# A change to a kernel

A Trainium2 kernel in Tile for eight cores. Each change is traced through the code before it is run; then its result is given, and at the end why.

## The inputs

From the reference program:

~~~python
kernel_name = 'mk_audio_tower_d1_tok_audfeat1024_r4_3d0579'
~~~

The reference program's inputs, by name, type and shape, before any split over the cores:

~~~text
x: bfloat16 [32, 128, 375]
L0_tok_W: bfloat16 [256, 128]
L0_tok_b: bfloat16 [256]
L0_attn_wq: bfloat16 [256, 256]
L0_attn_bq: bfloat16 [256]
L0_attn_wk: bfloat16 [128, 256]
L0_attn_bk: bfloat16 [128]
L0_attn_wv: bfloat16 [128, 256]
L0_attn_bv: bfloat16 [128]
L0_attn_wo: bfloat16 [256, 256]
L0_attn_bo: bfloat16 [256]
L0_attn_ln_g: bfloat16 [256]
L0_attn_ln_b: bfloat16 [256]
L0_ffn_w_gate: bfloat16 [1024, 256]
L0_ffn_w_up: bfloat16 [1024, 256]
L0_ffn_w_down: bfloat16 [256, 1024]
~~~

## The kernel

This version passes the check below. Parts that the changes do not touch are left out, as marked.

~~~python
import numpy as np
import concourse.bass as bass
from concourse import mybir
from concourse.mybir import AluOpType as A, ActivationFunctionType as F, AxisListType as X
from concourse.libnrt import PhysicalAddress
from concourse.replica_groups import get_dma_mask_from_physical, logical_to_physical_core_id
BF = mybir.dt.bfloat16
FP = mybir.dt.float32
FR = mybir.dt.float32r
H = mybir.dt.float16
MAGIC = 1536.0
NB, C, T, D, INNER = 4, 128, 375, 256, 1024
P = 125
NH, HK = 16, 8
EPS = 1e-5
def input_shard_spec():
    return {"x": (("core_a", "core_b", "hbm"), None, None)}
class V:
    def __init__(self, cls):
        self.cls, self.slot, self.left, self.hist = cls, None, 0, []
    @property
    def t(self):
        return self.slot
class Const:
    cls = None
    def __init__(self, t):
        self.t, self.hist = t, []
class Op:
    __slots__ = ("eng", "dur", "fn", "deps", "succ", "bufs", "due", "ready", "wait", "start", "end", "n", "rel")
class Plan:
    LAT = {"PE": 0.2, "DMA": 0.0}
    def __init__(self):
        self.ops, self.slots, self.end = [], {}, {}
    def add(self, eng, dur, fn, r=(), w=(), due=None, alloc=(), rel=0.0):
        o = Op()
        o.rel = rel
        o.eng, o.dur, o.fn, o.deps, o.succ, o.due, o.n = eng, dur, fn, set(), [], due, len(self.ops)
        key = lambda k: k if isinstance(k, tuple) else (k, None)
        bufs = {}
        for k, wr in [(key(k), False) for k in r] + [(key(k), True) for k in w]:
            obj, sub = k
            for sub2, wr2, o2 in obj.hist:
                if (wr or wr2) and (sub is None or sub2 is None or sub == sub2) and o2 is not o:
                    o.deps.add(o2)
            if obj.cls is not None:
                bufs[id(obj)] = obj
        for k in alloc:
            bufs[id(k)] = k
        for k, wr in [(key(k), False) for k in r] + [(key(k), True) for k in w]:
            obj, sub = k
            if wr and sub is None:
                obj.hist = []
            obj.hist.append((sub, wr, o))
        o.bufs = list(bufs.values())
        for v in o.bufs:
            v.left += 1
        for d in o.deps:
            d.succ.append(o)
        self.ops.append(o)
        return o
    def lat(self, a, b):
        if a.eng == "PE":
            return 0.0 if b.eng == "PE" else 0.2
        return 0.13 if a.eng == b.eng else 0.17
    def order(self):
        far = 1e9
        for o in reversed(self.ops):
            d = far if o.due is None else o.due
            for x in o.succ:
                d = min(d, x.due - x.dur - self.lat(o, x) - SLACK)
            o.due = d
        free = {c: [(0.0, t) for t in ts] for c, ts in self.slots.items()}
        avail = {}
        clock = {}
        for o in self.ops:
            o.wait, o.ready = len(o.deps), o.rel
            if not o.wait:
                avail.setdefault(o.eng, []).append(o)
        done = []
        while len(done) < len(self.ops):
            best = None
            for eng, lst in avail.items():
                now = clock.get(eng, 0.0)
                cand = []
                for o in lst:
                    t = max(now, o.ready)
                    need = {}
                    for v in o.bufs:
                        if v.slot is None:
                            need[v.cls] = need.get(v.cls, 0) + 1
                    for c, m in need.items():
                        if len(free[c]) < m:
                            t = None
                            break
                        t = max(t, sorted(f[0] for f in free[c])[m - 1])
                    if t is not None:
                        cand.append((t, o.due, o.n, o))
                if cand:
                    t0 = min(c[0] for c in cand)
                    c = min((c for c in cand if c[0] <= t0 + 1e-6), key=lambda c: (c[1], c[2]))
                    for x in sorted(cand, key=lambda c: (c[1], c[2])):
                        if x[1] < c[1] - AHEAD and x[0] < c[0] + c[3].dur - 0.05:
                            c = x
                            break
                    if best is None or (c[0], c[1], c[2]) < best[:3]:
                        best = c
            assert best is not None, "plan stuck"
            t, _, _, o = best
            for v in o.bufs:
                if v.slot is None:
                    f = free[v.cls]
                    f.sort(key=lambda x: x[0])
                    ok = [x for x in f if x[0] <= t + 1e-6]
                    f.remove(ok[0])
                    v.slot = ok[0][1]
            o.start, o.end = t, t + o.dur
            clock[o.eng] = o.end
            avail[o.eng].remove(o)
            done.append(o)
            for v in o.bufs:
                v.left -= 1
                v.freed = max(getattr(v, "freed", 0.0), o.end)
                if v.left == 0:
                    free[v.cls].append((v.freed + 0.2, v.slot))
            for x in o.succ:
                x.ready = max(x.ready, o.end + self.lat(o, x))
                x.wait -= 1
                if x.wait == 0:
                    avail.setdefault(x.eng, []).append(x)
        self.span = max(o.end for o in done)
        return sorted(done, key=lambda o: (o.start, o.n))
PERIOD = 9.5
AHEAD = 1e9
SLACK = 0.3
FILL = 60
class K:
    def __init__(self, tc, ins, outs, ctx):
        self.tc, self.nc, self.ins, self.out = tc, tc.nc, ins, outs[0]
        pool = lambda name, **kw: ctx.enter_context(tc.tile_pool(name=name, bufs=1, **kw))
        self.cp = pool("const")
        self.pp = pool("ps", space=bass.MemoryType.PSUM)
        self.P = Plan()
        ps = [self.pp.tile([128, 512], FP, name=f"ps{i}") for i in range(8)]
        self.P.slots["s"] = ps[:3]
        self.P.slots["av"] = ps[3:4]
        self.P.slots["m"] = ps[4:]
        for cls, n, shape, dt in (
            ("E", 6, [P, 1004], BF), ("z", 4, [128, T], FR), ("h3", 4, [P, 3, D], H), ("xT", 2, [128, 2, T], H),
            ("wq16", 2, [128, 2048], H), ("o", 6, [P, D], FP), ("f3", 5, [P, 3, D], FP), ("hT", 3, [128, 6, P], H),
            ("jk", 2, [P, D], BF), ("p", 4, [P, INNER], FP), ("p16", 2, [P, INNER], H), ("pT", 2, [128, 8, P], H),
            ("st", 12, [P, 3, 6], FP), ("t", 90, [P, 6], FP),
        ):
            self.P.slots[cls] = [self.c(shape, dt, f"{cls}_{i}") for i in range(n)]
    def c(self, shape, dt, name):
        return self.cp.tile(shape, dt, name=name)
    def k(self, shape, dt, name):
        return Const(self.c(shape, dt, name))
    def pe(self, dur, fn, r, w, **kw):
        return self.P.add("PE", dur, fn, r, w, **kw)
    def act(self, cols, fn, r, w, aps=0, sb=False, **kw):
        return self.P.add("ACT", (0.093 if sb else 0.051) + cols * 0.00084 + 0.093 * aps, fn, r, w, **kw)
    def dve(self, cols, fn, r, w, aps=0, rate=1.0, **kw):
        return self.P.add("DVE", 0.067 + cols * 0.00105 * rate + 0.06 * aps, fn, r, w, **kw)
    def pool_ts(self, cols, fn, r, w, aps=0, **kw):
        return self.P.add("POOL", 0.14 + cols * 0.00084 + 0.09 * aps, fn, r, w, **kw)
    def pool_tt(self, cols, fn, r, w, **kw):
        return self.P.add("POOL", 0.1 + cols * 0.00195, fn, r, w, **kw)
    def dma(self, at, fn, w):
        return self.P.add("DMA" + str(len(self.P.ops)), at, fn, (), w)
    def load(self):
        nc, ins = self.nc, self.ins
        self.row, self.bc, self.nat, self.x = {}, {}, {}, []
        self.at = 2.2
        def ld(eng, dst, src, w):
            self.at += 0.15
            self.dma(self.at, lambda: eng.dma_start(out=dst, in_=src), [w])
        xv = ins["x"][:].rearrange("b c t -> c b t")
        self.x = [self.k([128, T], BF, f"x{b}") for b in range(NB)]
        def ldx(b):
            ld(nc.sync, self.x[b].t[:], xv[:, b, :], self.x[b])
        def nat(key, nm, n, w, eng):
            t = self.nat[key] = self.k([128, n, w], BF, "nat_" + key)
            t.shape = (128, n, w)
            ld(eng, t.t[:], ins[nm][:].rearrange("(j p) d -> p j d", p=128), t)
        def row(key, nm, n, eng):
            t = self.row[key] = self.k([1, n], BF, "row_" + key)
            ld(eng, t.t[:], ins[nm][:].unsqueeze(0), t)
        ldx(0)
        nat("t", "L0_tok_W", 2, 128, nc.scalar)
        eye = nc.inline_tensor(np.eye(128, dtype=np.float16))
        self.ident = self.k([128, 128], H, "ident")
        ld(nc.sync, self.ident.t[:], eye[:, :], self.ident)
        nat("q", "L0_attn_wq", 2, 256, nc.scalar)
        row("tb", "L0_tok_b", 256, nc.sync)
        nat("k", "L0_attn_wk", 1, 256, nc.sync)
        nat("v", "L0_attn_wv", 1, 256, nc.scalar)
        for key, nm, n in (("bo", "L0_attn_bo", 256), ("bq", "L0_attn_bq", 256), ("bk", "L0_attn_bk", 128), ("bv", "L0_attn_bv", 128)):
            row(key, nm, n, nc.sync)
        ldx(1)
        nat("o", "L0_attn_wo", 2, 256, nc.sync)
        nat("g", "L0_ffn_w_gate", 8, 256, nc.sync)
        nat("u", "L0_ffn_w_up", 8, 256, nc.sync)
        nat("d", "L0_ffn_w_down", 2, 1024, nc.sync)
        for key, nm in (("lg", "L0_attn_ln_g"), ("lb", "L0_attn_ln_b")):
            t = self.bc[key] = self.k([128, 256], BF, "bc_" + key)
            ld(nc.sync, t.t[:], ins[nm][:].partition_broadcast(128), t)
        ldx(2)
        ldx(3)
    def ms(self, shape, dt, name, val, sl=None):
        t = self.k(shape, dt, name)
        self.P.add("POOL", 0.1 + np.prod(shape[1:]) * 0.0004, lambda: self.nc.gpsimd.memset(t.t[:] if sl is None else sl(t.t), val), (), [t])
        return t
    def consts(self):
        nc = self.nc
        self.decay = self.k([128, 1], FP, "decay")
        self.dve(1, lambda: nc.vector.memset(self.decay.t[:], 0.9), (), [self.decay])
        warm = self.k([128, 512], BF, "warm")
        self.dve(512, lambda: nc.vector.memset(warm.t[:], 0.0), (), [warm], rate=0.3)
        fill = V("m")
        for i in range(FILL):
            self.pe(0.215, lambda: nc.tensor.matmul(fill.t[:], warm.t[:, :128], warm.t[:], start=True, stop=True), [warm], [fill])
        self.ones_f = self.ms([128, 128], FP, "ones_f", 1.0)
        self.idb = self.k([128, 128], BF, "identb")
        self.pool_ts(128, lambda: nc.gpsimd.tensor_copy(out=self.idb.t[:], in_=self.ident.t[:]), [self.ident], [self.idb])
        one = self.ms([1, T], FP, "ones_fp", 1.0)
        self.ones_row = self.k([1, T], FR, "ones_row")
        self.pool_ts(T, lambda: nc.gpsimd.tensor_copy(out=self.ones_row.t[:], in_=one.t[:]), [one], [self.ones_row])
        self.one1 = self.ms([1, 1], FP, "one1", 1.0)
        self.mhalf = self.ms([128, 3], FP, "mhalf", -0.5)
        self.wT = {"q": self.ms([128, 2, 512], H, "wT_q", 0.0)}
        self.bq0 = self.ms([1, 512], FP, "bq0", 0.0)
        for e in self.P.slots["E"]:
            self.P.add("POOL", 0.1, lambda e=e: nc.gpsimd.memset(e[:, 1000:], 0.0))
        self.v, self.q, self.kk = [], [], []
        for b in range(NB):
            self.v.append(self.ms([P, 3, HK, 17], BF, f"v{b}", 1.0, lambda t: t[:, :, :, 16:17]))
            self.q.append(self.k([128, 2, 2, T], H, f"q{b}"))
            self.kk.append(self.ms([128, 2, T + 3], H, f"kk{b}", 0.0, lambda t: t[:, :, T:]))
        self.R = [self.k([P, NH], FP, f"R{u}") for u in range(3 * NB)]
        self.fin = [self.k([P, 3, D], BF, f"fin{b}") for b in range(NB)]
        self.hb = [self.k([P, 3, D], FP, f"hb{b}") for b in range(NB)]
        self.sc = {}
    def prep_tok(self):
        nc = self.nc
        self.tokT, self.tokC = self.k([128, 256], FR, "tokT"), self.k([128, 256], FR, "tokC")
        w, b = self.nat["t"], V("m")
        def tr():
            for j in range(2):
                nc.tensor.transpose(b.t[:].bitcast(BF)[:, 128 * j:128 * j + 128], w.t[:, j, :], self.idb.t[:])
        ps = lambda: b.t[:].bitcast(BF)[:, :256]
        self.pe(0.25, tr, [w, self.idb], [b])
        st, mv = self.k([128, 6], FP, "tok_st"), self.k([128, 2], FP, "tok_mv")
        self.dve(256, lambda: nc.vector.bn_stats(st.t[:], ps()), [b], [st])
        self.dve(6, lambda: nc.vector.bn_aggr(mv.t[:], st.t[:]), [st], [mv])
        self.dve(256, lambda: nc.vector.tensor_scalar(self.tokC.t[:], ps(), mv.t[:, 0:1], None, A.subtract), [b, mv], [self.tokC], aps=1)
        self.act(256, lambda: nc.scalar.copy(out=self.tokT.t[:], in_=ps()), [b], [self.tokT])
        tb, bo = self.row["tb"], self.row["bo"]
        st2, mv2 = self.k([1, 6], FP, "tb_st"), self.k([1, 2], FP, "tb_mv")
        self.tbc, self.tbo, tbf = self.k([1, 256], FR, "tbc"), self.k([1, 256], FR, "tbo"), self.k([1, 256], FP, "tbf")
        self.dve(256, lambda: nc.vector.bn_stats(st2.t[:], tb.t[:]), [tb], [st2])
        self.dve(6, lambda: nc.vector.bn_aggr(mv2.t[:], st2.t[:]), [st2], [mv2])
        self.dve(256, lambda: nc.vector.tensor_scalar(self.tbc.t[:], tb.t[:], mv2.t[:, 0:1], 20.0, A.subtract, A.mult), [tb, mv2], [self.tbc], aps=1)
        self.pool_tt(256, lambda: nc.gpsimd.tensor_tensor(tbf.t[:], tb.t[:], bo.t[:], A.add), [tb, bo], [tbf])
        self.pool_ts(256, lambda: nc.gpsimd.tensor_scalar(self.tbo.t[:], tbf.t[:], 20.0, 0.0, A.mult, A.add), [tbf], [self.tbo])
    def prep_scale(self, k, act):
        nc = self.nc
        w = self.nat[k]
        n = w.shape[1] * w.shape[2]
        part, sc, inv, b = self.k([128, 1], FP, "part_" + k), self.k([128, 1], FP, "sc_" + k), self.k([128, 1], FP, "inv_" + k), V("m")
        if act:
            junk = V("wq16")
            self.act(n, lambda: nc.scalar.activation(junk.t[:, :n].bitcast(BF), w.t[:].rearrange("p a b -> p (a b)"), F.Abs, accum_out=part.t[:]), [w], [part, junk], sb=True)
        else:
            self.dve(n, lambda: nc.vector.tensor_reduce(part.t[:], w.t[:], axis=X.XY, op=A.add, apply_absolute_value=True), [w], [part])
        self.pe(0.25, lambda: nc.tensor.matmul(b.t[:, :1], self.ones_f.t[:], part.t[:], start=True, stop=True), [part, self.ones_f], [b])
        self.dve(1, lambda: nc.vector.tensor_scalar(sc.t[:], b.t[:, :1], 1.0 / (128 * n), 1e-5, A.mult, A.max), [b], [sc])
        self.dve(1, lambda: nc.vector.reciprocal(inv.t[:], sc.t[:]), [sc], [inv])
        self.sc[k] = (sc, inv)
    def prep_w(self, k, pool=False):
        nc = self.nc
        w = self.nat[k]
        n, cols = w.shape[1], w.shape[2]
        kc = cols // 128
        inv, t = self.sc[k][1], V("wq16")
        tv = lambda: t.t[:, :n * cols].rearrange("p (a b) -> p a b", a=n)
        if pool:
            self.pool_ts(n * cols, lambda: nc.gpsimd.tensor_scalar(tv(), w.t[:], inv.t[:], MAGIC, A.mult, A.add), [w, inv], [t], aps=1)
        else:
            self.dve(n * cols, lambda: nc.vector.tensor_scalar(tv(), w.t[:], inv.t[:], MAGIC, A.mult, A.add), [w, inv], [t], aps=1, rate=0.6)
        self.dve(n * cols, lambda: nc.vector.tensor_scalar(tv(), tv(), MAGIC + 1, MAGIC - 1, A.min, A.max), [t], [t], rate=0.3)
        if k != "q":
            self.wT[k] = self.k([128, 2, 256] if k == "k" else [128, kc, n * 128], H, "wT_" + k)
        wt = self.wT[k]
        todo = [(a, c) for c in range(kc) for a in range(n)]
        for g0 in range(0, len(todo), 8):
            self.prep_group(k, wt, t, tv, todo[g0:g0 + 8], g0, pool)
    def prep_group(self, k, wt, t, tv, grp, g0, pool):
        nc = self.nc
        b = V("m")
        ps = lambda: b.t[:].bitcast(H)
        m = len(grp) * 128
        def tr():
            for i, (a, c) in enumerate(grp):
                nc.tensor.transpose(ps()[:, 128 * i:128 * i + 128], tv()[:, a, 128 * c:128 * c + 128], self.ident.t[:])
        self.pe(0.1 * len(grp), tr, [t, self.ident], [b])
        if k == "k":
            def ev(c):
                return lambda: nc.vector.tensor_scalar(
                    wt.t[:, c, :].rearrange("p (h r e) -> p h r e", r=2, e=16),
                    ps()[:, 128 * c:128 * c + 128].rearrange("p (h e) -> p h e", e=16).unsqueeze(2).broadcast_to([128, 8, 2, 16]),
                    -MAGIC, None, A.add)
            for c in range(2):
                self.dve(256, ev(c), [b], [(wt, c)])
        elif k == "q":
            def ev(i, o, c):
                dst = wt.t[:, c, 256 * o:256 * o + 256].rearrange("p (g m z) -> p m g z", g=2, z=32)[:, :, :, :16]
                src = lambda: ps()[:, 128 * i:128 * i + 128].rearrange("p (m g e) -> p m g e", g=2, e=16)
                if i % 2:
                    self.act(128, lambda: nc.scalar.activation(dst, src(), F.Copy, bias=-MAGIC), [b], [(wt, i)])
                else:
                    self.dve(128, lambda: nc.vector.tensor_scalar(dst, src(), -MAGIC, None, A.add), [b], [(wt, i)])
            for i, (o, c) in enumerate(grp):
                ev(i, o, c)
        else:
            dst = wt.t[:].rearrange("p a b -> p (a b)")[:, g0 * 128:g0 * 128 + m]
            if pool:
                self.act(m, lambda: nc.scalar.activation(dst, ps()[:, :m], F.Copy, bias=-MAGIC), [b], [(wt, g0)])
            else:
                self.dve(m, lambda: nc.vector.tensor_scalar(dst, ps()[:, :m], -MAGIC, None, A.add), [b], [(wt, g0)], rate=0.5)
    def prep_bias(self):
        nc = self.nc
        self.bqr, self.bkr, self.bvr, self.qks = self.k([1, 512], FP, "bqr"), self.k([1, 256], FP, "bkr"), self.k([1, 128], FR, "bvr"), self.k([128, 1], FP, "qks")
        sc = self.sc
        def place(o):
            return lambda: nc.gpsimd.tensor_scalar(
                self.bq0.t[:, 256 * o:256 * o + 256].rearrange("p (g m z) -> p m g z", g=2, z=32)[:, :, :, :16],
                self.row["bq"].t[:, 128 * o:128 * o + 128].rearrange("p (m g e) -> p m g e", g=2, e=16), 1.0, 0.0, A.mult, A.add)
        for o in range(2):
            self.pool_ts(128, place(o), [self.row["bq"]], [self.bq0])
        self.pool_ts(512, lambda: nc.gpsimd.tensor_scalar(self.bqr.t[:], self.bq0.t[:], sc["q"][1].t[0:1, :], 0.0, A.mult, A.add), [self.bq0, sc["q"][1]], [self.bqr], aps=1)
        self.pool_ts(256, lambda: nc.gpsimd.tensor_scalar(
            self.bkr.t[:].rearrange("p (h r e) -> p h r e", r=2, e=16),
            self.row["bk"].t[:].rearrange("p (h e) -> p h e", e=16).unsqueeze(2).broadcast_to([1, 8, 2, 16]),
            sc["k"][1].t[0:1, :], 0.0, A.mult, A.add), [self.row["bk"], sc["k"][1]], [self.bkr], aps=1)
        self.pool_ts(128, lambda: nc.gpsimd.tensor_scalar(self.bvr.t[:], self.row["bv"].t[:], sc["v"][1].t[0:1, :], 0.0, A.mult, A.add), [self.row["bv"], sc["v"][1]], [self.bvr], aps=1)
        bank = V("m")
        self.bcol = self.k([128, 6], FP, "bcol")
        def cols():
            for j in range(6):
                src = self.bqr.t[:, 128 * j:128 * j + 128] if j < 4 else self.bkr.t[:, 128 * j - 512:128 * j - 384]
                nc.tensor.matmul(bank.t[:, j:j + 1], src, self.one1.t[:], start=True, stop=True)
        self.pe(0.4, cols, [self.bqr, self.bkr, self.one1], [bank])
        self.dve(6, lambda: nc.vector.tensor_copy(out=self.bcol.t[:], in_=bank.t[:, :6]), [bank], [self.bcol])
        self.dve(1, lambda: nc.vector.tensor_scalar(self.qks.t[:], sc["q"][0].t[:], sc["k"][0].t[:], 0.25, A.mult, A.mult), [sc["q"][0], sc["k"][0]], [self.qks], aps=1)
    def rsqrt(self, src, get, add, n):
        nc = self.nc
        t, s = V("t"), V("t")
        self.dve(n, lambda: nc.vector.tensor_scalar(t.t[:, :n], get(), add, None, A.add), [src], [t])
        self.P.add("POOL", 0.45 + 0.12 * n, lambda: nc.gpsimd.tensor_tensor(s.t[:, :n], t.t[:, :n], self.mhalf.t[:P, :n], A.pow), [t, self.mhalf], [s])
        return s
    def quant_scales(self, am, s, s_ap, n, f=1.0):
        nc = self.nc
        a, deq, rd, mult = V("t"), V("t"), V("t"), V("t")
        self.dve(n, lambda: nc.vector.scalar_tensor_tensor(a.t[:, :n], am.t[:, :n], f, s_ap(), A.mult, A.mult), [am, s], [a])
        self.dve(n, lambda: nc.vector.tensor_scalar(deq.t[:, :n], a.t[:, :n], 1e-5, 1.0 / 127, A.max, A.mult), [a], [deq])
        self.dve(n, lambda: nc.vector.reciprocal(rd.t[:, :n], deq.t[:, :n]), [deq], [rd])
        self.dve(n, lambda: nc.vector.scalar_tensor_tensor(mult.t[:, :n], rd.t[:, :n], f, s_ap(), A.mult, A.mult), [rd, s], [mult])
        return deq, mult
    def scaled(self, src, sc, n, f=1.0):
        nc = self.nc
        d = V("t")
        self.dve(n, lambda: nc.vector.tensor_scalar(d.t[:, :n], src.t[:, :n], sc.t[:P, :], f, A.mult, A.mult), [src, sc], [d], aps=1)
        return d
    def stage_a(self, b):
        nc = self.nc
        x, zf, zb, ends = self.x[b], V("z"), V("z"), V("t")
        xe = self.k([128, 2], FP, f"ends{b}")
        d = self.decay.t[:].broadcast_to([128, T])
        self.dve(2, lambda: nc.vector.tensor_scalar(xe.t[:], x.t[:, ::T - 1], 10.0, None, A.mult), [x], [xe])
        self.dve(T, lambda: nc.vector.tensor_tensor_scan(zf.t[:], d, x.t[:], xe.t[:, 0:1], A.mult, A.add), [x, xe, self.decay], [zf], rate=2.0)
        self.dve(T, lambda: nc.vector.tensor_tensor_scan(zb.t[:, ::-1], d, x.t[:, ::-1], xe.t[:, 1:2], A.mult, A.add), [x, xe, self.decay], [zb], rate=2.0)
        def tok(bank, c, w, brow):
            sl = slice(c, T, 3)
            def fn():
                dst = bank.t[:P, D * (c % 2):D * (c % 2) + D]
                nc.tensor.matmul(dst, zf.t[:, sl], w.t[:], start=True, stop=False)
                nc.tensor.matmul(dst, zb.t[:, sl], w.t[:], start=False, stop=False)
                nc.tensor.matmul(dst, self.ones_row.t[:, :P], brow.t[:], start=False, stop=True)
            self.pe(0.33, fn, [zf, zb, w, brow, self.ones_row], [(bank, c % 2)])
        hc = [V("m"), V("m")]
        hv = lambda c: hc[c // 2].t[:P, D * (c % 2):D * (c % 2) + D]
        st, mv, am = V("st"), V("st"), V("t")
        def stat(c):
            key = (hc[c // 2], c % 2)
            tok(hc[c // 2], c, self.tokC, self.tbc)
            self.dve(256, lambda: nc.vector.bn_stats(st.t[:, c, :], hv(c)), [key], [(st, c)])
            self.dve(6, lambda: nc.vector.bn_aggr(mv.t[:, c, 0:2], st.t[:, c, :]), [(st, c)], [(mv, c)])
            self.dve(256, lambda: nc.vector.tensor_reduce(am.t[:, c:c + 1], hv(c), axis=X.X, op=A.max, apply_absolute_value=True), [key], [(am, c)])
        for c in range(3):
            stat(c)
        s = self.rsqrt(mv, lambda: mv.t[:, :, 1], 400 * EPS * EPS / (1 + EPS), 3)
        deq, mult = self.quant_scales(am, s, lambda: s.t[:, :3], 3, (1 + EPS) ** -0.5)
        x16, xq, pt, xT = V("h3"), V("h3"), V("m"), V("xT")
        ptv = lambda: pt.t[:].bitcast(H).rearrange("p (k n) -> p k n", k=2)
        def quant(c):
            self.act(256, lambda: nc.scalar.activation(x16.t[:, c, :], hv(c), F.Copy, bias=MAGIC, scale=mult.t[:, c:c + 1]), [(hc[c // 2], c % 2), mult], [(x16, c)], aps=1)
            self.dve(256, lambda: nc.vector.tensor_scalar(xq.t[:, c, :], x16.t[:, c, :], -MAGIC, deq.t[:, c:c + 1], A.add, A.mult), [(x16, c), deq], [(xq, c)], aps=1, rate=0.26)
            def tr():
                for k in range(2):
                    nc.tensor.transpose(ptv()[:, k, P * c + c:P * c + c + P], xq.t[:, c, 128 * k:128 * k + 128], self.ident.t[:P, :P])
            self.pe(0.12, tr, [(xq, c), self.ident], [(pt, c)])
        for c in range(3):
            quant(c)
        self.dve(750, lambda: nc.vector.tensor_copy(
            out=xT.t[:].rearrange("p k (c t) -> p k c t", c=3),
            in_=ptv()[:, :, :378].rearrange("p k (c t) -> p k c t", c=3)[:, :, :, :P]), [pt], [xT], rate=0.5)
        def proj(w, j):
            ps = V("m")
            def fn():
                for k in range(2):
                    nc.tensor.matmul(ps.t[:, :T], w.t[:, k, 128 * j:128 * j + 128], xT.t[:, k, :], start=(k == 0), stop=(k == 1))
            self.pe(0.32, fn, [w, xT], [ps])
            return ps
        def kproj(o):
            ps = proj(self.wT["k"], o)
            self.dve(T, lambda: nc.vector.tensor_scalar(self.kk[b].t[:, o, :T], ps.t[:, :T], self.bcol.t[:, 4 + o:5 + o], self.qks.t[:], A.add, A.mult), [ps, self.qks, self.bcol], [(self.kk[b], o)], aps=2)
        def qproj(o, g):
            ps = proj(self.wT["q"], 2 * o + g)
            self.act(T, lambda: nc.scalar.activation(self.q[b].t[:, o, g, :], ps.t[:, :T], F.Identity, bias=self.bcol.t[:, 2 * o + g:2 * o + g + 1]), [ps, self.bcol], [(self.q[b], (o, g))], aps=1)
        for o in range(2):
            kproj(o)
            for g in range(2):
                qproj(o, g)
        pv = V("m")
        def vproj():
            for c in range(3):
                o = pv.t[:P, 128 * c:128 * c + 128]
                sl = slice(P * c, P * c + P)
                for k in range(2):
                    nc.tensor.matmul(o, xT.t[:, k, sl], self.wT["v"].t[:, k, :], start=(k == 0), stop=False)
                nc.tensor.matmul(o, self.ones_row.t[:, :P], self.bvr.t[:], start=False, stop=True)
        self.pe(0.65, vproj, [xT, self.wT["v"], self.bvr, self.ones_row], [pv])
        self.dve(384, lambda: nc.vector.tensor_scalar(self.v[b].t[:, :, :, 0:16], pv.t[:P, :384].rearrange("p (c h e) -> p c h e", c=3, e=16),
                                                      self.sc["v"][0].t[:P, :], None, A.mult), [pv, self.sc["v"][0]], [self.v[b]], aps=1)
        hb = [V("m"), V("m")]
        for c in range(3):
            tok(hb[c // 2], c, self.tokT, self.tbo)
        self.act(512, lambda: nc.scalar.activation(self.hb[b].t[:, 0:2, :], hb[0].t[:P, :].rearrange("p (c d) -> p c d", c=2), F.Copy, scale=0.05), [hb[0]], [(self.hb[b], 0)])
        self.act(256, lambda: nc.scalar.activation(self.hb[b].t[:, 2, :], hb[1].t[:P, :D], F.Copy, scale=0.05), [hb[1]], [(self.hb[b], 1)])
    def attn(self, u):
        nc = self.nc
        b, c = divmod(u, 3)
        q, kk, v = self.q[b], self.kk[b], self.v[b]
        av = V("av")
        nsl = slice(P * c, P * c + P)
        def scores(mp, j, e):
            sc = [V("s"), V("s")]
            def mm():
                for w in range(2):
                    o, s = divmod(2 * j + w, 3)
                    for i in range(2):
                        m = 2 * mp + i
                        r = slice(32 * m, 32 * m + 32)
                        nc.tensor.matmul(sc[i].t[:, 250 * w:250 * w + 250].rearrange("p (g n) -> p g n", g=2),
                                         kk.t[r, o, P * s:P * s + 128], q.t[r, o, :, nsl], start=True, stop=True)
            def ex(i):
                self.act(500, lambda: nc.scalar.activation(e.t[:, 500 * i:500 * i + 500], sc[i].t[:P, :500], F.Exp), [sc[i]], [(e, i)])
            os = sorted({(2 * j + w) // 3 for w in range(2)})
            self.pe(0.23, mm, [(kk, o) for o in os] + [(q, (o, g)) for o in os for g in range(2)], sc)
            for i in range(2):
                ex(i)
        def avs(mp, o, es):
            def mm():
                for i in range(2):
                    m = 2 * mp + i
                    for g in range(2):
                        h = 8 * o + 2 * m + g
                        for s in range(3):
                            jj = 3 * o + s
                            off = 500 * i + 250 * (jj % 2) + P * g
                            nc.tensor.matmul(av.t[:, 17 * h:17 * h + 17], es[jj // 2].t[:, off:off + 128], v.t[:, s, 4 * o + m, :],
                                             start=(s == 0), stop=(s == 2))
            self.pe(0.33, mm, [es[o], es[o + 1], v], [(av, (mp, o))])
        for mp in range(2):
            es = []
            for j in range(3):
                es.append(V("E"))
                scores(mp, j, es[j])
                if j:
                    avs(mp, j - 1, es)
        avv = lambda: av.t[:P, :272].rearrange("p (h e) -> p h e", e=17)
        R = self.R[u]
        self.dve(60, lambda: nc.vector.reciprocal(R.t[:], avv()[:, :, 16]), [av], [R])
        o_ = self.o[u] = V("o")
        self.dve(256, lambda: nc.vector.tensor_tensor(o_.t[:].rearrange("p (h e) -> p h e", e=16), avv()[:, :, 0:16],
                                                      R.t[:].unsqueeze(2).broadcast_to([P, NH, 16]), A.mult), [av, R], [o_])
    def post(self, units):
        nc = self.nc
        G = len(units)
        st, mv = V("st"), V("st")
        def stats(src, get, i, st, mv):
            self.dve(256, lambda: nc.vector.bn_stats(st.t[:, i, :], get()), [src], [(st, i)])
            self.dve(6, lambda: nc.vector.bn_aggr(mv.t[:, i, 0:2], st.t[:, i, :]), [(st, i)], [(mv, i)])
# ... lines 504 to 520 left out
        deq, mult = self.quant_scales(am, r, lambda: r.t[:, :G], G, 16.0)
# ... lines 522 to 526 left out
        h2, hc, st2, mv2, am2 = V("f3"), V("f3"), V("st"), V("st"), V("t")
        def oproj(i, u):
            ps = V("m")
            def mm():
                for k in range(2):
                    nc.tensor.matmul(ps.t[:P, :D], oT.t[:, 2 * i + k, :], self.wT["o"].t[:, k, :], start=(k == 0), stop=(k == 1))
# ... lines 533 to 552 left out
        for i, u in enumerate(units):
            self.ffn(i, u, fT, cg, cc, h2, 30.0 + PERIOD * (u + 1))
    def ffn(self, i, u, fT, cg, cc, h2, due):
        nc = self.nc
        p = V("p")
        def half(hf):
            sl = slice(512 * hf, 512 * hf + 512)
            pg, pu = V("m"), V("m")
            def mm(ps, w):
                def fn():
                    for k in range(2):
                        nc.tensor.matmul(ps.t[:P, :], fT.t[:, 2 * i + k, :], self.wT[w].t[:, k, sl], start=(k == 0), stop=(k == 1))
                self.pe(0.45, fn, [fT, self.wT[w]], [ps], alloc=[p])
# ... lines 566 to 574 left out
        deq, mult = self.quant_scales(am, cc, lambda: cc.t[:, i:i + 1], 1)
# ... lines 576 to 581 left out
        pt, pT, ps = V("m"), V("pT"), V("m")
        ptv = lambda: pt.t[:].bitcast(H).rearrange("p (k n) -> p k n", k=8)
        for hf in range(2):
            def tr(hf=hf):
                for k in range(4 * hf, 4 * hf + 4):
                    nc.tensor.transpose(ptv()[:, k, :P], p16.t[:, 128 * k:128 * k + 128], self.ident.t[:P, :P])
# ... lines 588 to 592 left out
        def down():
            for k in range(8):
                nc.tensor.matmul(ps.t[:P, :D], pT.t[:, k, :], self.wT["d"].t[:, k, :], start=(k == 0), stop=(k == 7))
        self.pe(0.88, down, [pT, self.wT["d"]], [ps])
        fin = self.fin[u // 3]
        self.dve(256, lambda: nc.vector.scalar_tensor_tensor(fin.t[:, u % 3, :], ps.t[:P, :D], dq.t[:, 0:1], h2.t[:, i, :], A.mult, A.add),
                 [ps, dq, (h2, i)], [(fin, u % 3)], aps=1, due=due)
    def transp(self, src, G):
        nc = self.nc
        pt, dst = V("m"), V("hT")
        ptv = lambda: pt.t[:].bitcast(H).rearrange("p (k n) -> p k n", k=8)
        for i in range(G):
            def tr(i=i):
                for k in range(2):
                    nc.tensor.transpose(ptv()[:, 2 * i + k, :P], src.t[:, i, 128 * k:128 * k + 128], self.ident.t[:P, :P])
            self.pe(0.12, tr, [(src, i), self.ident], [(pt, i)])
        self.dve(250 * G, lambda: nc.vector.tensor_scalar(dst.t[:, :2 * G, :], ptv()[:, :2 * G, :P], -MAGIC, None, A.add), [pt], [dst], rate=0.5)
        return dst
    def build(self, send):
        self.o = {}
        self.load()
        self.consts()
        self.prep_tok()
        for k in "qkv":
            self.prep_scale(k, act=k == "q")
        for k in "qkv":
            self.prep_w(k)
        self.prep_bias()
        for b in range(NB):
            self.stage_a(b)
        for k in "ogud":
            self.prep_scale(k, act=k != "o")
            self.prep_w(k, pool=k != "o")
        for u in range(3 * NB):
            self.attn(u)
        for g in GROUPS:
            self.post(g)
        for b in range(NB):
            self.P.add("POOL", 0.5, lambda b=b: send(b), [self.fin[b]], (), due=30.0 + PERIOD * 3 * (b + 1) + 1)
    def emit(self):
        ops = self.P.order()
        with self.tc.manual_schedule():
            for o in ops:
                o.fn()
GROUPS = [[0, 1, 2], [3, 4, 5], [6, 7, 8], [9], [10], [11]]
def gather_plan(arm):
    r = arm.logical % 8
    root = logical_to_physical_core_id(arm.logical - r, arm.node_id_4)
    pa = PhysicalAddress.from_phys(root, node_id=arm.node_id_4)
    return r, pa, get_dma_mask_from_physical(arm.pa.phys, root)
def gather_total(arm):
    root = logical_to_physical_core_id(arm.logical, arm.node_id_4)
    return sum(get_dma_mask_from_physical(logical_to_physical_core_id(arm.logical + r, arm.node_id_4), root).bit_count() for r in range(1, 8))
def kernel(tc, ins, outs):
    from contextlib import ExitStack
    nc = tc.nc
    out = outs[0]
    with ExitStack() as ctx:
        land = nc.dram_tensor("land", [NB, 8, P, 3 * D], BF)
# ... lines 652 to 669 left out
~~~

## The check

Each version is built for the chip and then run in the instruction-level simulator with its race detector on. The run must end, and the outputs must be finite and agree with the reference within bounds. A version can fail by a data race, a semaphore race, a deadlock, NaN or inf, wrong values, a read of memory that it has not written, or a refusal by the build. The simulator fills memory that was never written with NaN and refuses most reads of bytes that still belong to an earlier tile. Tile gives a tile its slot at its first write; tiles of one tag take their slots in the order in which the code first writes them, while other ready work may be reordered; a deadlock over slots is found when the kernel is built.

## Change 1, to the kernel above

~~~diff
--- before.py
+++ after.py
@@ -30,7 +30,7 @@
 class Plan:
     LAT = {"PE": 0.2, "DMA": 0.0}
     def __init__(self):
-        self.ops, self.slots, self.end = [], {}, {}
+        self.ops, self.slots, self.filler = [], {}, None
     def add(self, eng, dur, fn, r=(), w=(), due=None, alloc=(), rel=0.0):
         o = Op()
         o.rel = rel
@@ -76,8 +76,8 @@
             o.wait, o.ready = len(o.deps), o.rel
             if not o.wait:
                 avail.setdefault(o.eng, []).append(o)
-        done = []
-        while len(done) < len(self.ops):
+        done, nfill = [], 0
+        while len(done) - nfill < len(self.ops):
             best = None
             for eng, lst in avail.items():
                 now = clock.get(eng, 0.0)
@@ -106,6 +106,16 @@
                         best = c
             assert best is not None, "plan stuck"
             t, _, _, o = best
+            if o.eng == "PE" and self.filler:
+                g = clock.get("PE", 0.0)
+                f = [x for x in free["m"] if x[0] <= g]
+                while f and t - g > 0.45:
+                    x = Op()
+                    x.eng, x.start, x.end, x.due, x.n, x.succ = "PE", g, g + 0.25, 1e9, 0, []
+                    x.fn = self.filler(f[0][1])
+                    done.append(x)
+                    g = x.end
+                    nfill += 1
             for v in o.bufs:
                 if v.slot is None:
                     f = free[v.cls]
@@ -129,10 +139,12 @@
                     avail.setdefault(x.eng, []).append(x)
         self.span = max(o.end for o in done)
         return sorted(done, key=lambda o: (o.start, o.n))
-PERIOD = 9.5
+PERIOD = 11.0
 AHEAD = 1e9
-SLACK = 0.3
-FILL = 60
+SLACK = 1.0
+FILL = 20
+HBREL = 16.0
+PEF = 1.15
 class K:
     def __init__(self, tc, ins, outs, ctx):
         self.tc, self.nc, self.ins, self.out = tc, tc.nc, ins, outs[0]
@@ -145,7 +157,7 @@
         self.P.slots["av"] = ps[3:4]
         self.P.slots["m"] = ps[4:]
         for cls, n, shape, dt in (
-            ("E", 6, [P, 1004], BF), ("z", 4, [128, T], FR), ("h3", 4, [P, 3, D], H), ("xT", 2, [128, 2, T], H),
+            ("E", 6, [P, 1004], BF), ("z", 5, [128, T], FR), ("h3", 4, [P, 3, D], H), ("xT", 2, [128, 2, T], H),
             ("wq16", 2, [128, 2048], H), ("o", 6, [P, D], FP), ("f3", 5, [P, 3, D], FP), ("hT", 3, [128, 6, P], H),
             ("jk", 2, [P, D], BF), ("p", 4, [P, INNER], FP), ("p16", 2, [P, INNER], H), ("pT", 2, [128, 8, P], H),
             ("st", 12, [P, 3, 6], FP), ("t", 90, [P, 6], FP),
@@ -156,7 +168,7 @@
     def k(self, shape, dt, name):
         return Const(self.c(shape, dt, name))
     def pe(self, dur, fn, r, w, **kw):
-        return self.P.add("PE", dur, fn, r, w, **kw)
+        return self.P.add("PE", dur * PEF, fn, r, w, **kw)
     def act(self, cols, fn, r, w, aps=0, sb=False, **kw):
         return self.P.add("ACT", (0.093 if sb else 0.051) + cols * 0.00084 + 0.093 * aps, fn, r, w, **kw)
     def dve(self, cols, fn, r, w, aps=0, rate=1.0, **kw):
@@ -216,6 +228,7 @@
         self.dve(1, lambda: nc.vector.memset(self.decay.t[:], 0.9), (), [self.decay])
         warm = self.k([128, 512], BF, "warm")
         self.dve(512, lambda: nc.vector.memset(warm.t[:], 0.0), (), [warm], rate=0.3)
+        self.P.filler = lambda bank: lambda: nc.tensor.matmul(bank[:, :], warm.t[:, :128], warm.t[:], start=True, stop=True)
         fill = V("m")
         for i in range(FILL):
             self.pe(0.215, lambda: nc.tensor.matmul(fill.t[:], warm.t[:, :128], warm.t[:], start=True, stop=True), [warm], [fill])
@@ -225,10 +238,10 @@
         one = self.ms([1, T], FP, "ones_fp", 1.0)
         self.ones_row = self.k([1, T], FR, "ones_row")
         self.pool_ts(T, lambda: nc.gpsimd.tensor_copy(out=self.ones_row.t[:], in_=one.t[:]), [one], [self.ones_row])
-        self.one1 = self.ms([1, 1], FP, "one1", 1.0)
+        self.one1 = self.ms([1, 1], BF, "one1", 1.0)
         self.mhalf = self.ms([128, 3], FP, "mhalf", -0.5)
         self.wT = {"q": self.ms([128, 2, 512], H, "wT_q", 0.0)}
-        self.bq0 = self.ms([1, 512], FP, "bq0", 0.0)
+        self.bq0 = self.ms([1, 512], BF, "bq0", 0.0)
         for e in self.P.slots["E"]:
             self.P.add("POOL", 0.1, lambda e=e: nc.gpsimd.memset(e[:, 1000:], 0.0))
         self.v, self.q, self.kk = [], [], []
@@ -249,17 +262,17 @@
                 nc.tensor.transpose(b.t[:].bitcast(BF)[:, 128 * j:128 * j + 128], w.t[:, j, :], self.idb.t[:])
         ps = lambda: b.t[:].bitcast(BF)[:, :256]
         self.pe(0.25, tr, [w, self.idb], [b])
-        st, mv = self.k([128, 6], FP, "tok_st"), self.k([128, 2], FP, "tok_mv")
-        self.dve(256, lambda: nc.vector.bn_stats(st.t[:], ps()), [b], [st])
-        self.dve(6, lambda: nc.vector.bn_aggr(mv.t[:], st.t[:]), [st], [mv])
-        self.dve(256, lambda: nc.vector.tensor_scalar(self.tokC.t[:], ps(), mv.t[:, 0:1], None, A.subtract), [b, mv], [self.tokC], aps=1)
-        self.act(256, lambda: nc.scalar.copy(out=self.tokT.t[:], in_=ps()), [b], [self.tokT])
+        sm, nm = self.k([128, 1], FP, "tok_sum"), self.k([128, 1], FP, "tok_nm")
+        self.act(256, lambda: nc.scalar.activation(self.tokT.t[:], ps(), F.Copy, accum_out=sm.t[:]), [b], [self.tokT, sm], aps=1)
+        self.pool_ts(1, lambda: nc.gpsimd.tensor_scalar(nm.t[:], sm.t[:], -1.0 / 256, 0.0, A.mult, A.add), [sm], [nm])
+        self.act(256, lambda: nc.scalar.activation(self.tokC.t[:], ps(), F.Identity, bias=nm.t[:]), [b, nm], [self.tokC], aps=1)
         tb, bo = self.row["tb"], self.row["bo"]
-        st2, mv2 = self.k([1, 6], FP, "tb_st"), self.k([1, 2], FP, "tb_mv")
+        sm2, nm2 = self.k([1, 1], FP, "tb_sum"), self.k([1, 1], FP, "tb_nm")
         self.tbc, self.tbo, tbf = self.k([1, 256], FR, "tbc"), self.k([1, 256], FR, "tbo"), self.k([1, 256], FP, "tbf")
-        self.dve(256, lambda: nc.vector.bn_stats(st2.t[:], tb.t[:]), [tb], [st2])
-        self.dve(6, lambda: nc.vector.bn_aggr(mv2.t[:], st2.t[:]), [st2], [mv2])
-        self.dve(256, lambda: nc.vector.tensor_scalar(self.tbc.t[:], tb.t[:], mv2.t[:, 0:1], 20.0, A.subtract, A.mult), [tb, mv2], [self.tbc], aps=1)
+        tbj = self.k([1, 256], FP, "tbj")
+        self.act(256, lambda: nc.scalar.activation(tbj.t[:], tb.t[:], F.Copy, accum_out=sm2.t[:]), [tb], [tbj, sm2], aps=1, sb=True)
+        self.pool_ts(1, lambda: nc.gpsimd.tensor_scalar(nm2.t[:], sm2.t[:], -1.0 / 256, 0.0, A.mult, A.add), [sm2], [nm2])
+        self.pool_ts(256, lambda: nc.gpsimd.tensor_scalar(self.tbc.t[:], tb.t[:], nm2.t[:], 20.0, A.add, A.mult), [tb, nm2], [self.tbc], aps=1)
         self.pool_tt(256, lambda: nc.gpsimd.tensor_tensor(tbf.t[:], tb.t[:], bo.t[:], A.add), [tb, bo], [tbf])
         self.pool_ts(256, lambda: nc.gpsimd.tensor_scalar(self.tbo.t[:], tbf.t[:], 20.0, 0.0, A.mult, A.add), [tbf], [self.tbo])
     def prep_scale(self, k, act):
@@ -328,29 +341,29 @@
             else:
                 self.dve(m, lambda: nc.vector.tensor_scalar(dst, ps()[:, :m], -MAGIC, None, A.add), [b], [(wt, g0)], rate=0.5)
     def prep_bias(self):
-        nc = self.nc
-        self.bqr, self.bkr, self.bvr, self.qks = self.k([1, 512], FP, "bqr"), self.k([1, 256], FP, "bkr"), self.k([1, 128], FR, "bvr"), self.k([128, 1], FP, "qks")
-        sc = self.sc
+        nc, sc = self.nc, self.sc
+        self.bvr, self.qks = self.k([1, 128], FR, "bvr"), self.k([128, 1], FP, "qks")
+        bk0 = self.k([1, 256], BF, "bk0")
         def place(o):
             return lambda: nc.gpsimd.tensor_scalar(
                 self.bq0.t[:, 256 * o:256 * o + 256].rearrange("p (g m z) -> p m g z", g=2, z=32)[:, :, :, :16],
                 self.row["bq"].t[:, 128 * o:128 * o + 128].rearrange("p (m g e) -> p m g e", g=2, e=16), 1.0, 0.0, A.mult, A.add)
         for o in range(2):
             self.pool_ts(128, place(o), [self.row["bq"]], [self.bq0])
-        self.pool_ts(512, lambda: nc.gpsimd.tensor_scalar(self.bqr.t[:], self.bq0.t[:], sc["q"][1].t[0:1, :], 0.0, A.mult, A.add), [self.bq0, sc["q"][1]], [self.bqr], aps=1)
         self.pool_ts(256, lambda: nc.gpsimd.tensor_scalar(
-            self.bkr.t[:].rearrange("p (h r e) -> p h r e", r=2, e=16),
+            bk0.t[:].rearrange("p (h r e) -> p h r e", r=2, e=16),
             self.row["bk"].t[:].rearrange("p (h e) -> p h e", e=16).unsqueeze(2).broadcast_to([1, 8, 2, 16]),
-            sc["k"][1].t[0:1, :], 0.0, A.mult, A.add), [self.row["bk"], sc["k"][1]], [self.bkr], aps=1)
+            1.0, 0.0, A.mult, A.add), [self.row["bk"]], [bk0], aps=1)
         self.pool_ts(128, lambda: nc.gpsimd.tensor_scalar(self.bvr.t[:], self.row["bv"].t[:], sc["v"][1].t[0:1, :], 0.0, A.mult, A.add), [self.row["bv"], sc["v"][1]], [self.bvr], aps=1)
         bank = V("m")
         self.bcol = self.k([128, 6], FP, "bcol")
         def cols():
             for j in range(6):
-                src = self.bqr.t[:, 128 * j:128 * j + 128] if j < 4 else self.bkr.t[:, 128 * j - 512:128 * j - 384]
+                src = self.bq0.t[:, 128 * j:128 * j + 128] if j < 4 else bk0.t[:, 128 * j - 512:128 * j - 384]
                 nc.tensor.matmul(bank.t[:, j:j + 1], src, self.one1.t[:], start=True, stop=True)
-        self.pe(0.4, cols, [self.bqr, self.bkr, self.one1], [bank])
-        self.dve(6, lambda: nc.vector.tensor_copy(out=self.bcol.t[:], in_=bank.t[:, :6]), [bank], [self.bcol])
+        self.pe(0.3, cols, [self.bq0, bk0, self.one1], [bank])
+        for k, sl in (("q", slice(0, 4)), ("k", slice(4, 6))):
+            self.dve(4, lambda k=k, sl=sl: nc.vector.tensor_scalar(self.bcol.t[:, sl], bank.t[:, sl], sc[k][1].t[:], None, A.mult), [bank, sc[k][1]], [(self.bcol, k)], aps=1)
         self.dve(1, lambda: nc.vector.tensor_scalar(self.qks.t[:], sc["q"][0].t[:], sc["k"][0].t[:], 0.25, A.mult, A.mult), [sc["q"][0], sc["k"][0]], [self.qks], aps=1)
     def rsqrt(self, src, get, add, n):
         nc = self.nc
@@ -379,14 +392,18 @@
         self.dve(2, lambda: nc.vector.tensor_scalar(xe.t[:], x.t[:, ::T - 1], 10.0, None, A.mult), [x], [xe])
         self.dve(T, lambda: nc.vector.tensor_tensor_scan(zf.t[:], d, x.t[:], xe.t[:, 0:1], A.mult, A.add), [x, xe, self.decay], [zf], rate=2.0)
         self.dve(T, lambda: nc.vector.tensor_tensor_scan(zb.t[:, ::-1], d, x.t[:, ::-1], xe.t[:, 1:2], A.mult, A.add), [x, xe, self.decay], [zb], rate=2.0)
-        def tok(bank, c, w, brow):
+        z = V("z")
+        if b:
+            self.pool_tt(T, lambda: nc.gpsimd.tensor_tensor(z.t[:], zf.t[:], zb.t[:], A.add), [zf, zb], [z])
+        else:
+            self.dve(T, lambda: nc.vector.tensor_tensor(z.t[:], zf.t[:], zb.t[:], A.add), [zf, zb], [z])
+        def tok(bank, c, w, brow, rel=0.0):
             sl = slice(c, T, 3)
             def fn():
                 dst = bank.t[:P, D * (c % 2):D * (c % 2) + D]
-                nc.tensor.matmul(dst, zf.t[:, sl], w.t[:], start=True, stop=False)
-                nc.tensor.matmul(dst, zb.t[:, sl], w.t[:], start=False, stop=False)
+                nc.tensor.matmul(dst, z.t[:, sl], w.t[:], start=True, stop=False)
                 nc.tensor.matmul(dst, self.ones_row.t[:, :P], brow.t[:], start=False, stop=True)
-            self.pe(0.33, fn, [zf, zb, w, brow, self.ones_row], [(bank, c % 2)])
+            self.pe(0.35, fn, [z, w, brow, self.ones_row], [(bank, c % 2)], rel=rel)
         hc = [V("m"), V("m")]
         hv = lambda c: hc[c // 2].t[:P, D * (c % 2):D * (c % 2) + D]
         st, mv, am = V("st"), V("st"), V("t")
@@ -423,10 +440,10 @@
             return ps
         def kproj(o):
             ps = proj(self.wT["k"], o)
-            self.dve(T, lambda: nc.vector.tensor_scalar(self.kk[b].t[:, o, :T], ps.t[:, :T], self.bcol.t[:, 4 + o:5 + o], self.qks.t[:], A.add, A.mult), [ps, self.qks, self.bcol], [(self.kk[b], o)], aps=2)
+            self.dve(T, lambda: nc.vector.tensor_scalar(self.kk[b].t[:, o, :T], ps.t[:, :T], self.bcol.t[:, 4 + o:5 + o], self.qks.t[:], A.add, A.mult), [ps, self.qks, (self.bcol, "k")], [(self.kk[b], o)], aps=2)
         def qproj(o, g):
             ps = proj(self.wT["q"], 2 * o + g)
-            self.act(T, lambda: nc.scalar.activation(self.q[b].t[:, o, g, :], ps.t[:, :T], F.Identity, bias=self.bcol.t[:, 2 * o + g:2 * o + g + 1]), [ps, self.bcol], [(self.q[b], (o, g))], aps=1)
+            self.act(T, lambda: nc.scalar.activation(self.q[b].t[:, o, g, :], ps.t[:, :T], F.Identity, bias=self.bcol.t[:, 2 * o + g:2 * o + g + 1]), [ps, (self.bcol, "q")], [(self.q[b], (o, g))], aps=1)
         for o in range(2):
             kproj(o)
             for g in range(2):
@@ -444,7 +461,7 @@
                                                       self.sc["v"][0].t[:P, :], None, A.mult), [pv, self.sc["v"][0]], [self.v[b]], aps=1)
         hb = [V("m"), V("m")]
         for c in range(3):
-            tok(hb[c // 2], c, self.tokT, self.tbo)
+            tok(hb[c // 2], c, self.tokT, self.tbo, rel=HBREL)
         self.act(512, lambda: nc.scalar.activation(self.hb[b].t[:, 0:2, :], hb[0].t[:P, :].rearrange("p (c d) -> p c d", c=2), F.Copy, scale=0.05), [hb[0]], [(self.hb[b], 0)])
         self.act(256, lambda: nc.scalar.activation(self.hb[b].t[:, 2, :], hb[1].t[:P, :D], F.Copy, scale=0.05), [hb[1]], [(self.hb[b], 1)])
     def attn(self, u):
@@ -634,7 +651,7 @@
         with self.tc.manual_schedule():
             for o in ops:
                 o.fn()
-GROUPS = [[0, 1, 2], [3, 4, 5], [6, 7, 8], [9], [10], [11]]
+GROUPS = [[0], [1, 2], [3, 4], [5, 6], [7, 8], [9, 10], [11]]
 def gather_plan(arm):
     r = arm.logical % 8
     root = logical_to_physical_core_id(arm.logical - r, arm.node_id_4)
~~~

### Trace

1. Hunks in diff order.
   - `Plan.__init__`: field `end` goes, `filler` comes (None).
   - `order`: `nfill` counter, loop bound `len(done) - nfill`, and a block that appends extra PE ops writing a bank from `free["m"]`.
   - Constants: PERIOD 11, SLACK 1, FILL 20, HBREL 16, PEF 1.15.
   - Class "z": 5 slots instead of 4, each [128, 375] FR.
   - `pe`: durations times PEF.
   - `consts`: `self.P.filler` reads `warm` and writes all of a bank; `one1` and `bq0` become BF.
   - `prep_tok`: bn_stats replaced by ScalarE accumulators and GpSimd arithmetic; new tiles tok_sum, tok_nm, tb_sum, tb_nm, tbj.
   - `prep_bias`: `bqr`, `bkr` removed, `bk0` [1,256] BF added, `bcol` scaled in two column groups.
   - `stage_a`: `z = zf + zb`, two matmuls per `tok`, `rel` for the second use, `bcol` keyed "q" and "k".
   - GROUPS: seven groups of one or two units.

2. Loop bound. Each filler adds one to `done` and one to `nfill`, so `len(done) - nfill` counts real ops only. The filler has `succ = []` and is never put in `avail`. The loop ends after all real ops, and `self.span` needs only `x.end`, which is set. Closed.

3. Can a filler hit a bank in use? `AHEAD = 1e9` keeps the look-ahead swap from firing, and `best` is the least start over all engines, so planned starts do not decrease. `f` keeps slots with free time at most g, and a slot's free time is the last user's end plus 0.2. Users planned afterwards start at t or later, while fillers start between g and t. In emitted order the filler follows the old reader and precedes the new writer. Its writes are ordinary traced instructions with `start=True` over the whole bank, and the next user's first matmul carries `start=True` too. The Trainium skill's PSUM page says `first_mm` clears the written bits of the bank and quadrants, so leftover filler sums are not added. This closes for the bank.

4. Can a filler run before `warm` is written? Its function reads `warm.t[:, :128]` and `warm.t[:]`, but the filler has no deps: it is made with `Op()` directly, not with `add`. Its only placement is `g = clock.get("PE", 0.0)`, which is 0.0 before the first PE op. So the start of the first PE op decides.

5. Start of `warm`'s memset. Two DVE ops have no deps: decay's memset and warm's. DVE takes the least `(due, n)` at equal time. `decay` feeds the scans and through them the `fin` ops with a finite due. `warm` feeds only the FILL matmuls, whose chain has no due, so its due is near 1e9. `decay` also has the smaller n. Thus decay runs first:
   - decay: 0.067 + 1*0.00105 = 0.06805, from 0 to 0.06805.
   - warm: 0.067 + 512*0.00105*0.3 = 0.22828, from 0.06805 to 0.29633.

   No other DVE work is ready then: the first DMA ends at 2.35.

6. First PE op. FILL matmul 0 depends on `warm`; `lat` from DVE to PE is 0.17, so it is ready at 0.46633. Could another PE op come earlier? `prep_tok`'s transposes need the W load, and the scale matmuls need `part`, which also needs a load; all exceed 2.35. So t = 0.46633 for the first PE op.

7. The filler test for that op. `self.P.filler` was set while the ops were built, before `order()`, so it is true. g = 0.0, and `free["m"]` holds four slots with time 0.0, so f has four entries (the FILL op takes its slot only after this block). `t - g` = 0.46633 > 0.45: one filler is appended with start 0.0, end 0.25, n 0. Next g = 0.25, difference 0.21633, loop ends. Exactly one early filler results.

8. Emission. `sorted(done, key=lambda o: (o.start, o.n))` puts this filler at key (0.0, 0), beside the first DMA op with n = 0, ahead of decay's memset, and ahead of warm's memset at 0.06805. `emit` calls `o.fn()` in that order under `manual_schedule`. So the matmul reading `warm` is traced before the only instruction that writes `warm`. Does any line reorder it? Dependencies come from traced order: the memset becomes a later write that must follow the read, not a producer. `warm` has no other writer. The read is of 128 partitions by 512 BF never written. This does not depend on runtime timing, since the plan is computed with fixed numbers.

9. Later fillers. After FILL runs, every filler has start above 0.466, past warm's memset at 0.068, so they read zeros. Closed.

10. Class "z". Each batch holds zf, zb and z; five slots allow a batch plus two scans. Could the plan stick with zf and zb of several batches holding all five? `xb` loads arrive apart (x0 at 2.35, x1 later by a dozen 0.15 steps), and due favours earlier batches; no stuck state follows from the printed lines.

11. `prep_tok`. accum_out gives row sums; times -1/256 gives the negative mean; `F.Identity` with that bias centres. `tbc` is (tb - mean)*20. GpSimd reads only SBUF here (sm, tb, sm2, nm2), so no PSUM rule is touched. `z` sums equal the two former matmuls up to rounding. Closed.

12. `prep_bias`. bq0 zeros come from the memset, 16 of each 32 are placed, bk0 is fully written (256 columns), `one1` is BF so both operands are BF. The matmul gives raw biases in columns 0 to 5, scaled by `sc[k][1]`, replicated on 128 partitions by the ones matmul. Columns 0-3 and 4-5 match the readers' keys "q" and "k". Closed.

13. GROUPS cover units 0 to 11 once; `post` is partly left out, so its handling of smaller G is not followed further.

14. Weighing. Step 8 is certain from fixed plan numbers: a matmul on unwritten `warm` is the first PE instruction. Its product is discarded, so NaN in an output is less likely than the read itself being refused. The possible stall in step 10 ranks below it. The forecast is a failure by a read of memory never written.

Verdict before the run: it reads memory that it has not written, or goes out of bounds (chance of passing: 5 in 100).

### Result

The version read memory that it had not written, or went out of bounds.

~~~text
concourse.bass_interp.WorkerFailure: Worker process crashed during simulation: 1 (exit code 1), 2 (exit code 1), 3 (exit code 1), 4 (exit code 1), 5 (exit code 1), 6 (exit code 1), 7 (exit code 1), 8 (exit code 1)
Worker 1 raised RuntimeError: Attempt to read data for sbuf tensor warm_278 (id: 172) accessed memory that's uninitialized
(The other workers' errors are in this exception's `raised`, and on stderr.)
~~~

## Trying a fix

Step 8 names this fault. `warm_278` in the message is the tile `warm`, read by the filler planned at 0.0, before its memset at 0.06805. The default in `clock.get("PE", 0.0)` admits it; fillers must be held back until a planned PE operation has waited for `warm`.

~~~diff
--- before.py
+++ after.py
@@ -107,5 +107,5 @@
             assert best is not None, "plan stuck"
             t, _, _, o = best
-            if o.eng == "PE" and self.filler:
+            if o.eng == "PE" and self.filler and "PE" in clock:
                 g = clock.get("PE", 0.0)
                 f = [x for x in free["m"] if x[0] <= g]
~~~

`clock` gains its PE entry with the first FILL matmul, which depends on `warm`, so every remaining filler starts after it and sorts behind the memset. Fillers change neither `clock` nor `free`, so the real operations keep the plan that already built, which speaks against a stuck plan over "z". What remains is a fault hidden behind the early stop: later filler writes into banks, the new bias path, or the smaller groups in left-out lines of `post`. That risk looks modest. Chance of passing: 86 in 100.

The patched version passed the check.

The run confirms that the read of `warm` was the whole failure and that the plan still builds; the patched version was not run on a chip. The patch cures the fault, as each remaining filler follows a planned PE operation that waited for the memset. It gives up the single filler at 0.0. The new bias path and the smaller groups passed as part of the whole, and no run tested them alone.

## Why change 1 failed

The rule, from the check and the message, is that a plain matmul's read of unwritten memory is refused. Before the change each PE read of `warm` was declared through `add`, whose `hist` placed it after its writer; a filler is built outside `add` and has no such tie.

On a chip (not run) the product would be discarded: by the PSUM page a later `start=True` matmul overwrites, and so does a 2-byte transpose. The next writer of the first-filled bank is the first `FILL` matmul, which carries `start=True` and covers the whole bank, so only the checker objects.

The trace in hindsight. Steps 5 to 8 decided it, and their arithmetic recounts exactly. Step 3 goes beyond the printed lines in "the next user's first matmul carries `start=True` too": several next users, such as `tr` in `prep_tok`, are transposes with no such flag printed, and they overwrite by the PSUM page's rule. Its "keeps the look-ahead swap from firing" does not follow either: an op without a due, such as an `E` memset, has due 1e9, so `x[1] < c[1] - AHEAD` holds for any `x` whose due is negative. The early filler does not turn on this, since the FILL matmul was then the only ready PE op and `decay` already had the lesser due on DVE. Step 10 is false in "x1 later by a dozen 0.15 steps": `ldx(1)` is the twelfth load, so x1 ends at 4.0, eleven steps (1.65) after 2.35. Step 10's stall, left open, is settled: the program was built and reached the simulator, so the plan did not stick. Steps 8 and 14 assumed nothing under `manual_schedule` would reorder the read, and the message bears that out. Step 13 rested on `post`, partly left out; the patched version, with the same groups, passed.

To carry over. When a planner inserts instructions without dependencies, compute the start of the first one inserted, with the engine clock at its default of 0.0, and check that the writer of each operand is emitted earlier.
